# A change to a kernel

A Trainium2 kernel in raw Bass. Each change is traced through the code before it is run; then its result is given, and at the end why.

## The inputs

From the reference program:

~~~python
kernel_name = 'mk_xattn_ffn_d1_seqx_r2_d04bd8'
~~~

The reference program's inputs, by name, type and shape:

~~~text
x: float32 [4, 2048, 512]
ctx_768: float32 [4, 77, 384]
L0_xattn_Wq: float32 [512, 512]
L0_xattn_bq: float32 [512]
L0_xattn_Wk: float32 [384, 512]
L0_xattn_bk: float32 [512]
L0_xattn_Wv: float32 [384, 512]
L0_xattn_bv: float32 [512]
L0_xattn_Wo: float32 [512, 512]
L0_xattn_bo: float32 [512]
L0_ffn_expert_embeddings: float32 [8, 512]
L0_ffn_first_linear: float32 [8, 1024, 512]
L0_ffn_second_linear: float32 [8, 512, 1024]
~~~

## The kernel

This version passes the check below. Parts that the changes do not touch are left out, as marked.

~~~python
from contextlib import ExitStack
import numpy as np
import concourse.bass as bass
from concourse import mybir
F32 = mybir.dt.float32
F16 = mybir.dt.float16
BF16 = mybir.dt.bfloat16
I32 = mybir.dt.int32
U32 = mybir.dt.uint32
ALU = mybir.AluOpType
ACT = mybir.ActivationFunctionType
AX_X = mybir.AxisListType.X
RMAX = bass.bass_isa.ReduceOp.max
P = 128
# ... lines 15 to 26 left out
E, I, CAP = 8, 1024, 1024
# ... lines 28 to 42 left out
PRODUCTS = ((1, 0), (2, 0), (5, 0), (6, 0), (1, 1), (7, 0),
# ... lines 44 to 48 left out
LOADS = "l_k l_wq l_v l_wo l_em l_b3 l_w1 l_w2"
FROM_PE = "early tx q s pv o t2 lg pos inv w1p gT f1 f2 prod"
FROM_ACT = ("kvf n1 hi kb0 xTh qf low e phi of x1T bend pick ex w1hi w2hi xn xhi hhi part thi")
FROM_DVE = ("v zero amax scale fact bos lo kb1 own embc lns lna seed1 normv raw mx "
            "cl sm r xTl x1 l2s l2a seed2 lgc dd mask pm sx gd put pickv acc up idx w1x w2x w1y w1s w2s w1lo w2lo "
# ... lines 54 to 73 left out
def xattn_moe(nc, x, ctxT, wq, bq, wk, bk, wv, bv, wo, bo, embT, w1T, w2T, out, xrow):
    ctx = ExitStack()
    with ctx:
# ... lines 77 to 79 left out
        def size_of(shape, dt):
            return (int(np.prod(shape[1:])) * (2 if dt in (F16, BF16) else 4) + 31) // 32 * 32
# ... lines 82 to 197 left out
        stage1 = sb("stage1", [P, 4096], F32)
# ... lines 199 to 223 left out
        S = {n: ctx.enter_context(nc.semaphore(n))
             for n in " ".join((LOADS, FROM_PE, FROM_ACT, FROM_DVE, FROM_POOL)).split() + rings}
# ... lines 226 to 244 left out
        quarter = lambda i, j: stage1[:, :].rearrange("p (c n) -> p c n", c=4)[:, 2 * j:2 * j + 2, D * i:D * i + D]
# ... lines 246 to 283 left out
        def sum_of(n):
            if not 0 <= n < len(PRODUCTS):
                return None
            p, j = PRODUCTS[n]
            return (11, j) if p == 2 else (12, j) if p == 3 else (22, j) if p == c22_at(j) else None
        order_of = []
        for n, (p, j) in enumerate(PRODUCTS + ((0, 0), (0, 0))):
# ... lines 291 to 297 left out
        sums_at = [sum_of(n) for n in range(len(PRODUCTS)) if sum_of(n)]
        parts_at = [product for product in PRODUCTS if product[0] in (1, 6, 7)]
        def m_count(e, p, j):
            return len(PRODUCTS) * (e - 1) + PRODUCTS.index((p, j)) + 1
# ... lines 302 to 306 left out
            i, half = c // 10 - 1, c % 10 - 1
            return hT[:, a, 4 * i + j, D * half:D * half + D]
        def w1_count(e, n=7):
            return 4 + 7 * (e - 1) + n if e else 4
        rows = lambda table, e, s: bass.IndirectOffsetOnAxis(table[:, 8 * e + s:8 * e + s + 1].bitcast(U32), 0)
        def w_parts(e, m, k):
            dst = w1s if m == 1 else w2s
            return [dst[:, a].rearrange("p c n -> p (c n)")[:, k * 1024:(k + 1) * 1024] for a in range(2)]
        def attention_done(eng):
            eng.wait_ge(S["sx"], len(RG))
            eng.wait_ge(S["st_s0"], 16 * 3)
            eng.wait_ge(S["st_s1"], 16 * 2)
            eng.wait_ge(S["x1T"], T)
            eng.wait_ge(S["olo"], 2 * NG)
            eng.wait_ge(S["o"], T)
            eng.wait_ge(S["lg"], T)
            eng.wait_ge(S["ex"], len(RG))
            eng.wait_ge(S["pn"], T)
            eng.wait_ge(S["pT0"], 16 * NG)
            eng.wait_ge(S["pT1"], 16 * NG)
            eng.wait_ge(S["pv"], 2 * NG)
            eng.wait_ge(S["l2a"], T)
            for i in range(XO):
                eng.wait_ge(S[f"st{i}"], 32 * ((T - 1 - i) // XO + 1))
        def sync(sp):
            def load_x(t):
                if RT + XT <= t < T:
                    sp.wait_ge(S["n1"], t - XT + 1)
                if RT <= t < T:
                    sp.dma_start(xt[:, t % XT, :], x_t[t]).then_inc(S[f"l_x{t % XT}"], 16)
            def load_r(t):
                if RT <= t < T:
                    sp.wait_ge(S["x1"], t - RT + 1)
                if 0 <= t < T:
                    sp.dma_start(xr[:, t % RT, :], x_t[t]).then_inc(S[f"l_r{t % RT}"], 16)
            def load_s(t):
                if 10 <= t < T:
                    sp.wait_ge(S["lns"], t - 1)
                if 8 <= t < T:
                    sp.dma_start(xs[:, t % 2, :], x_t[t]).then_inc(S[f"l_s{t % 2}"], 16)
            def store_o(t):
                if 0 <= t < T:
                    sp.wait_ge(S["x1"], t + 1)
                    sp.dma_start(o_t[t], x1[:, t % XO, :]).then_inc(S[f"st{t % XO}"], 16)
            def store_x(t):
                if 0 <= t < T:
                    sp.wait_ge(S["x1"], t + 1)
                    sp.dma_start(xr_t[t][:, 0:D], x1[:, t % XO, :]).then_inc(S[f"st{t % XO}"], 16)
            def store_s(R):
                t0, t1 = r_span[R]
                sp.wait_ge(S["gd"], R + 1)
                sp.dma_start(xrow.rearrange("(t p) c -> p t c", p=P)[:, t0:t1, D:XR],
                             stt[:, R % 2, 0:t1 - t0, :]).then_inc(S[f"st_s{R % 2}"], 16)
            def p_T(t):
                if not 0 <= t < T:
                    return
                G, j = divmod(t, TG)
                if G >= 2:
                    sp.wait_ge(S["pv"], 2 * (G - 1))
                sp.wait_ge(S["plo"], t + 1)
                sp.dma_start_transpose(pT[:, G % 2].rearrange("p a c n -> p (a c) n")[:, :, j * P:(j + 1) * P],
                                       ph[:, t % 2].rearrange("p a n -> p (a n)")).then_inc(S[f"pT{t % 2}"], 16)
            def values_place(b, k):
                if not (0 <= b < B and 0 <= k < len(pieces)):
                    return
                n, c, h, lo, hi = pieces[k]
                if k == 0:
                    sp.wait_ge(S["vz"], b + 1)
                    sp.wait_ge(S["lo"], 3)
                sp.dma_start(vb[lo - P * c:hi - P * c, b, :, n, (h % 4) * DH:(h % 4) * DH + DH],
                             vsh[lo - NKV * h:hi - NKV * h, :, b, DH * head_at(h):DH * (head_at(h) + 1)]
                             ).then_inc(S[f"vb{b}"], 16)
            def load_w(e, m):
                st, w, n = (stage1, w1T, 4) if m == 1 else (stage2, w2T, 8)
                if e:
                    sp.wait_ge(S[f"w{m}lo"], 4 * e if m == 2 else w1_count(e - 1))
                elif m == 1:
                    sp.wait_ge(S["pv"], 2 * ((B - 1) * TPB // TG))
                    sp.wait_ge(S["s"], (B - 1) * TPB)
                else:
# ... lines 387 to 392 stand in the diff
                if p == 0 and e == 1:
                    sp.wait_ge(S["f1"], f1_count(0, 15))
                elif p == 0:
                    sp.wait_ge(S["prod"], m_count(e - 1, 3, 3))
                sp.dma_start_transpose(xS[:, 0:12, p * P:(p + 1) * P], xh[z][:, 0:1536]).then_inc(S[f"xT{z}"], 16)
            def sums_T(e, p):
                z = p % 2
                sp.wait_ge(S["tlo"], 4 * (e - 1) + p + 1)
                sp.dma_start_transpose(xS[:, 12:28, p * P:(p + 1) * P],
                                       xh[z][:, 1536:3584]).then_inc(S[f"xT{2 + z}"], 16)
            sp.dma_start(ctxs[:, :, :], ctxT.rearrange("(c p) n -> p c n", p=P)).then_inc(S["l_k"], 16)
            sp.dma_start(wkf[:, :, :], wk.rearrange("(c p) n -> p c n", p=P)).then_inc(S["l_k"], 16)
            sp.dma_start(bks[:, :], bk).then_inc(S["l_k"], 16)
            sp.dma_start(bqs[:, :], bq).then_inc(S["l_k"], 16)
            load_r(0)
            load_r(1)
            sp.dma_start(wqf[:, :, :], wq.rearrange("(c p) n -> p c n", p=P)).then_inc(S["l_wq"], 16)
            load_r(2)
            load_r(3)
            sp.dma_start(wvf[:, :, :], wv.rearrange("(c p) n -> p c n", p=P)).then_inc(S["l_v"], 16)
            sp.dma_start(bvrow[:, :], bv).then_inc(S["l_v"], 16)
            load_r(4)
            load_x(5)
            load_x(6)
            load_x(7)
            sp.dma_start(embs[:, :, :], embT.rearrange("(c p) n -> p c n", p=P)).then_inc(S["l_em"], 16)
            load_s(8)
            load_s(9)
            sp.dma_start(bos[:, :], bo.partition_broadcast(P)).then_inc(S["l_wo"], 16)
            wo_j = wo.rearrange("(j g d) n -> j d g n", j=4, g=4)
            for j in range(4):
                sp.dma_start(wof[DH * j:DH * (j + 1), :, :], wo_j[j]).then_inc(S["l_wo"], 16)
            for h in range(-7, T):
                p_T(h + 4)
                if h + 14 >= RT + XT:
                    load_x(h + 14)
                if h >= 1:
                    load_r(h + 4)
                for t in stats_at(h + 1):
                    load_s(t)
                if -5 <= h <= -3:
                    for k in range(9 * (h + 5), 9 * (h + 6)):
                        values_place(0, k)
                if h == -2:
                    sp.wait_ge(S["made"], 5)
                    sp.wait_ge(S["bor"], 1)
                    for i in range(3):
                        sp.dma_start(bo3[i:i + 1, :], bot[0:1, i, :]).then_inc(S["l_b3"], 16)
                store_x(h)
                store_o(h)
                b, beat = (h + 18) // 16, (h + 18) % 16
                if 1 <= b < B:
                    values_place(b, 2 * beat)
                    values_place(b, 2 * beat + 1)
                if h == 50:
                    load_w(0, 1)
                if h == 56:
                    load_w(0, 2)
                if h in (22, 38, 54):
                    store_s((h - 22) // 16)
            store_s(3)
            store_s(4)
            load_w(1, 1)
            for e in range(1, E):
                load_w(e, 2)
                raw_T(e, 0)
                raw_T(e, 1)
                sums_T(e, 0)
                raw_T(e, 2)
                sums_T(e, 1)
                raw_T(e, 3)
# ... lines 464 to 470 stand in the diff
                t0, t1 = x_batch[b]
                n = t1 - t0
                y, v, h, mean = rs1[:, t0:t1], nw[:, 0, 0:n], nw[:, 1, 0:n], mv1[:, t0:t1, 0]
                pool.wait_ge(S["seed1"], b - 1)
                chain.up(pool.tensor_scalar(mean, mean, -1.0, None, ALU.mult))
                yield
                yield from newton(v, y, h, y, 3)
                pool.wait_ge(S["chain"], chain.n)
                pool.tensor_tensor(mean, mean, y, ALU.mult).then_inc(S["normp"], 1)
                yield
            def newton(v, y, h, o, times, done=None):
                for _ in range(times):
                    if chain.n:
                        pool.wait_ge(S["chain"], chain.n)
                    chain.up(pool.tensor_tensor(h, y, y, ALU.mult))
                    yield
                    pool.wait_ge(S["chain"], chain.n)
                    chain.up(pool.tensor_tensor(h, h, v, ALU.mult))
                    yield
                    pool.wait_ge(S["chain"], chain.n)
                    chain.up(pool.tensor_scalar(h, h, -0.5, 1.5, ALU.mult, ALU.add))
                    yield
                    pool.wait_ge(S["chain"], chain.n)
                    ins = pool.tensor_tensor(o, h, y, ALU.mult)
                    if done is None:
                        chain.up(ins)
                    else:
                        ins.then_inc(S[done], 1)
                    yield
            def norm2_pool(R):
                n = RG[R]
                v, y, h, o = nw2[:, 0, 0:n], nw2[:, 1, 0:n], nw2[:, 2, 0:n], stt[:, R % 2, 0:n, 0]
                pool.wait_ge(S["seed2"], R + 1)
                yield from newton(v, y, h, y, 2)
                yield from newton(v, y, h, o, 1, "n2p")
            def q_lo(G, g):
                if 0 <= G < NG:
                    pool.wait_ge(S["qf"], 4 * G + g + 1)
                    pool.tensor_tensor(qT[:, G % 2, 1, g, :], partq[:, g % 2, :], qT[:, G % 2, 0, g, :],
                                       ALU.subtract).then_inc(S["qlo"], 1)
            def o_lo(G, half):
                if 0 <= G < NG:
                    pool.wait_ge(S["of"], 2 * G + half + 1)
                    pool.tensor_tensor(o_both(G, 1, half), parto[:, half, :], o_both(G, 0, half),
                                       ALU.subtract).then_inc(S["olo"], 1)
            def p_norm(t):
                if not 0 <= t < T:
                    return
                if t < 2:
                    pool.wait_ge(S["kb0"], 2)
                    pool.wait_ge(S["kb1"], 6)
                    pool.wait_ge(S["lo"], 3)
                    pool.memset(ph[:, t, :, KALL:NCH * P], 0.0).then_inc(S["pz"], 1)
                pool.wait_ge(S["r"], t + 1)
                pool.tensor_scalar(rr[:, t % 2, :], rr[:, t % 2, :], PSC, None, ALU.mult).then_inc(S["rs"], 1)
                pool.wait_ge(S["rs"], t + 1)
                pool.tensor_tensor(heads(t), heads(t), rr[:, t % 2, :].unsqueeze(2).to_broadcast([P, HEADS, NKV]),
                                   ALU.mult).then_inc(S["pn"], 1)
            def p_lo(t):
                if 0 <= t < T:
                    pool.wait_ge(S["phi"], t + 1)
                    pool.tensor_tensor(ph[:, t % 2, 1, 0:KALL], sd[:, t % SDB, :], ph[:, t % 2, 0, 0:KALL],
                                       ALU.subtract).then_inc(S["plo"], 1)
            def bias_rows():
                pool.wait_ge(S["bos"], 1)
                for i in range(3):
                    if i:
                        pool.wait_ge(S["chain"], chain.n)
                    ins = pool.tensor_copy(bot[0:1, i, :], bos[0:1, :])
                    if i == 2:
                        ins.then_inc(S["bor"], 1)
                        return
                    k = chain.up(ins)
                    pool.wait_ge(S["chain"], k)
                    chain.up(pool.tensor_tensor(bos[0:1, :], bos[0:1, :], bot[0:1, i, :], ALU.subtract))
            def all_max(n, order):
                pool.wait_ge(S["amax"], order)
                pool.partition_all_reduce(scr[:, 10 + n:11 + n], scr[:, n:n + 1], P, RMAX).then_inc(S["allmax"], 1)
            def weight_max(e, m):
                n = w_scale(e, m)
# ... lines 551 to 566 left out
                    pool.wait_ge(S["xlo"], 8)
                if e or s >= 4:
                    pool.wait_ge(S["y"], 8 * e + s - 3)
                pool.indirect_dma_start(og[:, s % 4, :], None, out, rows(gix, e, s), bounds_check=N - 1,
                                        oob_is_err=False).then_inc(S[f"g_o{s % 4}"], 16)
            def row_sums(e, p):
                q = 4 * (e - 1) + p
                b11, b21 = xg[:, p, 0:256], xg[:, p, 256:512]
                b12, b22 = xg[:, p + 4, 0:256], xg[:, p + 4, 256:512]
                pool.wait_ge(S["xlo"], 8 + 2 * (q + 1))
                pool.tensor_tensor(b11, b12, b11, ALU.subtract).then_inc(S["tsum"], 1)
                pool.wait_ge(S["tsum"], 4 * q + 1)
                pool.tensor_tensor(b12, b22, b12, ALU.subtract).then_inc(S["tsum"], 1)
                pool.wait_ge(S["tsum"], 4 * q + 2)
                pool.tensor_tensor(b22, b22, b11, ALU.subtract).then_inc(S["tsum"], 1)
                pool.wait_ge(S["tsum"], 4 * q + 3)
                pool.tensor_tensor(b21, b21, b22, ALU.subtract).then_inc(S["tsum"], 1)
            def scatter(e, s):
                pool.wait_ge(S["y"], 8 * e + s + 1)
                pool.indirect_dma_start(out, rows(idx, e, s), ys[:, s % 4, :], None, bounds_check=N - 1,
                                        oob_is_err=False).then_inc(S[f"sc{s % 4}"], 16)
            pool.memset(warm[:, :], 0.0).then_inc(S["made"], 1)
            pool.wait_ge(S["made"], 1)
            pool.partition_all_reduce(warm[:, 1:2], warm[:, 0:1], P, RMAX).then_inc(S["made"], 1)
            pool.memset(identf[:, :], 0.0)
            pool.memset(onesh[:, :], 1.0).then_inc(S["made"], 1)
            pool.wait_ge(S["made"], 3)
            pool.affine_select(out=identf[:, :], in_=identf[:, :], compare_op=ALU.not_equal, fill=1.0, base=0,
                               pattern=[[-1, P]], channel_multiplier=1).then_inc(S["made"], 1)
            pool.memset(onesf[:, :], 1.0)
            pool.memset(onesb[:, :], 1.0)
            pool.memset(bo3[:, :], 0.0)
            pool.affine_select(out=trih[:, :], in_=onesh[:, :], compare_op=ALU.is_ge, fill=0.0, base=0,
                               pattern=[[1, P]], channel_multiplier=-1)
            pool.memset(orow[:, :], 1.0)
            pool.memset(stt[:, :, :, :].rearrange("p a b c -> p (a b c)"), 0.0).then_inc(S["made"], 1)
            for b in range(B):
                pool.memset(vb[:, b].rearrange("p a c k -> p (a c k)").bitcast(F32), 0.0).then_inc(S["vz"], 1)
            pool.wait_ge(S["zero"], 1)
            all_max(0, 1)
            all_max(1, 2)
            q_lo(0, 0)
            q_lo(0, 1)
            q_lo(0, 2)
            q_lo(0, 3)
            first = iter(())
            second = iter(())
            for h in range(-7, T):
                G, half = divmod(h, 2)
                Q, part = divmod(h + 9, 2)
                if h == -7:
                    all_max(3, 3)
                    all_max(2, 4)
                if h == -3:
                    bias_rows()
                for b in range(2, len(XB)):
                    if h == seed_at(b) + 1:
                        first = norm_pool(b)
                if h == -5:
                    steps(first, 99)
                if h in (16, 32, 48, 61):
                    second = norm2_pool({16: 0, 32: 1, 48: 2, 61: 3}[h])
                if h == 61:
                    steps(second, 99)
                p_norm(h + 5)
                steps(first, 4)
                steps(second, 2)
                q_lo(Q, 2 * part)
                steps(first, 3)
                o_lo(G + 1, half)
                q_lo(Q, 2 * part + 1)
                steps(first, 9)
                steps(second, 2)
                p_lo(h + 5)
            attention_done(pool)
            pool.wait_ge(S["idx"], 2)
            for s in range(8):
                gather_x(0, s)
            weight_max(0, 2)
            for e in range(E):
# ... lines 647 to 652 stand in the diff
                    weight_max(e + 1, 1)
                    for p in range(4):
                        row_sums(e + 1, p)
                for s in range(8):
                    scatter(e, s)
                    if s < 4:
                        gather_o(e, s + 4)
                    if e + 1 < E and s == 3:
                        weight_max(e + 1, 2)
            for z in range(4):
                pool.wait_ge(S[f"sc{z}"], 32 * E)
        def scalar(act):
            def keys_bias(g):
                act.wait_ge(S["early"], g + 1)
                act.activation(kf[:, g, :], bS[g % 2][:, 0:B * NKV], ACT.Identity,
                               bias=bks[:, g:g + 1]).then_inc(S["kvf"], 1)
            def values_copy(b):
                act.wait_ge(S["early"], 6 + b if b < 2 else 7 + b)
                act.copy(vf[0:NKV, b, :], (bS[2 + b] if b < 2 else bA[0])[0:NKV, :]).then_inc(S["kvf"], 1)
            def keys_place(j):
                src = ksh[32 * j:32 * j + 32, 0, :].rearrange("p (g b k) -> p g b k", g=4, b=B)
                for b in range(B):
                    ins = act.copy(kbv(b, 0)[32 * j:32 * j + 32, :, j, :], src[:, :, b, :])
                ins.then_inc(S["kb0"], 1)
            def ln1_apply(t):
                if not 0 <= t < T:
                    return
                if t in (0, 2):
                    act.wait_ge(S["normv"], t // 2 + 1)
                for b in range(2, len(XB)):
                    if t == x_batch[b][0]:
                        act.wait_ge(S["normp"], b - 1)
                if t >= 2:
                    act.wait_ge(S["tx"], t - 1)
                if t < RT:
                    act.wait_ge(S[f"l_r{t}"], 16)
                else:
                    act.wait_ge(S[f"l_x{t % XT}"], x_count(t))
                src = xr[:, t, :] if t < RT else xt[:, t % XT, :]
                act.activation(xnf[:, t % 2, :], src, ACT.Identity, scale=rs1[:, t:t + 1],
                               bias=nm1[:, t:t + 1]).then_inc(S["n1"], 1)
            def tx_hi(t):
                if not 0 <= t < T:
                    return
                G, j = divmod(t, TG)
                if G >= 2 and j == 0:
                    act.wait_ge(S["q"], 4 * (G - 1))
                act.wait_ge(S["tx"], t + 1)
                act.copy(xnT[:, G % 2, 0:4, j * P:(j + 1) * P],
                         bT[:, :].rearrange("p (k n) -> p k n", k=4)).then_inc(S["xTh"], 1)
            def q_hi(G, g):
                if not 0 <= G < NG:
                    return
                n = 4 * G + g
                src = bA[q_bank(G, g)][:, 0:GW]
                if n == 0:
                    act.wait_ge(S["fact"], 1)
                if G >= 2 and g == 0:
                    act.wait_ge(S["s"], TG * (G - 1))
                act.wait_ge(S["q"], n + 1)
                act.activation(qT[:, G % 2, 0, g, :], src, ACT.Identity, bias=bqt[:, g:g + 1])
                if n >= 2:
                    act.wait_ge(S["qlo"], n - 1)
                act.activation(partq[:, g % 2, :], src, ACT.Identity, bias=bqt[:, g:g + 1]).then_inc(S["qf"], 1)
            def s_min(t):
                if 0 <= t < T:
                    act.wait_ge(S["cl"], t + 1)
                    act.activation(sd[:, t % SDB, :], sd[:, t % SDB, :], ACT.Relu, scale=-1.0).then_inc(S["low"], 1)
            def s_exp(t):
                if not 0 <= t < T:
                    return
                if t == 0:
                    act.wait_ge(S["fact"], 2)
                act.wait_ge(S["low"], t + 1)
                act.activation(sd[:, t % SDB, :], sd[:, t % SDB, :], ACT.Exp, scale=lim[:, 4:5]).then_inc(S["e"], 1)
            def p_hi(t):
                if not 0 <= t < T:
                    return
                if t < 2:
                    act.wait_ge(S["pz"], t + 1)
# ... lines 733 to 784 left out
            def w_hi(e, m, k):
                n = w_scale(e, m)
                st = stage1 if m == 1 else stage2
# ... lines 788 to 801 left out
            def left_hi(e, n):
# ... lines 803 to 805 left out
                elif n == 0:
                    act.wait_ge(S["prod"], m_count(e - 1, 3, 3))
# ... lines 808 to 829 left out
            def part_out(e, p, j):
# ... lines 831 to 833 left out
                act.wait_ge(S["prod"], m_count(e, p, j))
# ... lines 835 to 840 left out
            def last_hi(e, j):
                act.wait_ge(S["prod"], m_count(e, 4, j))
# ... lines 843 to 957 left out
            for e in range(1, E):
# ... lines 959 to 975 left out
                for n, (p, j) in enumerate(PRODUCTS):
# ... lines 977 to 991 left out
        def tensor(pe):
# ... lines 993 to 1186 left out
            def ffn1(e, n, part=None):
# ... lines 1188 to 1192 left out
                if n == 0 and part != 1:
                    pe.wait_ge(S["w1lo"], 4)
# ... lines 1195 to 1207 left out
            def product(e, p, j):
                bank = hb[{2: 2, 3: 3, 5: 3}.get(p, j % 2)]
                if p == 1 and j == 0:
                    pe.wait_ge(S["w1lo"], w1_count(e, 3))
                    pe.wait_ge(S["xT0"], 32 * e)
                    pe.wait_ge(S["xT1"], 32 * e)
                if p == 5 and j == 0:
                    pe.wait_ge(S["w1lo"], w1_count(e))
# ... lines 1216 to 1236 left out
                ins.then_inc(S["prod"], 1)
# ... lines 1238 to 1331 left out
            for e in range(E):
                if e:
                    for p, j in PRODUCTS:
# ... lines 1335 to 1337 left out
        def vector(dve):
# ... lines 1339 to 1600 left out
                k = then(dve.tensor_tensor(gw[:, 0:n, 1], gw[:, 0:n, 0], ex[:, 0:n], ALU.mult))
                yield
                dve.wait_ge(S["v"], k)
                k = then(dve.tensor_tensor(flat(own_pm), flat(oh[:, 0:n]), gates2, ALU.mult))
                yield
                dve.wait_ge(S["v"], k)
                dve.tensor_tensor(stt[:, R % 2, 0:n, 2:2 + E], own_pm[:, :, 0, :], own_pm[:, :, 1, :],
                                  ALU.add).then_inc(S["gd"], 1)
                yield
                dve.wait_ge(S["mask"], R + 1)
                k = then(dve.tensor_reduce(cumr[:, :], mask[:, 0:n, :].rearrange("p j e -> p e j"), AX_X, ALU.add))
                yield
            def ranking(R):
                n = RG[R]
                pos = bM[:, 128:128 + n * E].rearrange("p (j e) -> p j e", j=n)
                dve.wait_ge(S["v"], v.n)
                dve.wait_ge(S["pos"], R + 1)
                then(dve.tensor_tensor(cumh[:, :], cumh[:, :], cumr[:, :], ALU.add))
                dve.tensor_tensor(pm[:, 0:n, 0, :], oh[:, 0:n, 0, :], pos, ALU.mult)
                dve.tensor_tensor(pm[:, 0:n, 1, :], oh[:, 0:n, 1, :], pos, ALU.mult).then_inc(S["pm"], 1)
                yield
                dve.wait_ge(S["pm"], R + 1)
                k = then(dve.tensor_reduce(pk[:, 0:n, :], pm[:, 0:n, :, :], AX_X, ALU.add))
                yield
                dve.wait_ge(S["v"], k)
                k = then(dve.tensor_scalar(pi[:, 0:n, :], pk[:, 0:n, :], -1.0, None, ALU.add))
                yield
                dve.wait_ge(S["v"], k)
                then(dve.tensor_scalar(hc[:, 1, 0:n, :], pi[:, 0:n, :], 7, None, ALU.bitwise_and))
                then(dve.tensor_scalar(hc[:, 0, 0:n, :], pi[:, 0:n, :], 3, None, ALU.arith_shift_right))
                yield
                if R >= 2:
                    dve.wait_ge(S["pick"], TG * sum(TG * G < r_span[R - 2][1] for G in act_ones))
                dve.wait_ge(S["v"], v.n)
                k = then(dve.tensor_copy(hcf[:, 0:n, :], hc[:, 1, 0:n, :]))
                then(dve.tensor_copy(rowf[:, R % 2, 0:n, :], hc[:, 0, 0:n, :]))
                yield
                dve.wait_ge(S["v"], v.n)
                dve.scalar_tensor_tensor(colf[:, R % 2, 0:n, :], ef[:, 0:n, :], 8.0, hcf[:, 0:n, :], ALU.mult,
                                         ALU.add).then_inc(S["sx"], 1)
                yield
            def value(G):
                R = span_of[TG * G]
                j0 = TG * G - r_span[R][0]
                col = colf[:, R % 2, j0:j0 + TG, :].rearrange("p j k -> p (j k)")
                if G >= 4:
                    dve.wait_ge(S["inv"], G - 3)
                dve.wait_ge(S["sx"], R + 1)
                dve.tensor_tensor(put[:, G % 4].rearrange("p j k n -> p (j k) n"),
                                  iota[:, 0:64].unsqueeze(1).to_broadcast([P, 2 * TG, 64]),
                                  col.unsqueeze(2).to_broadcast([P, 2 * TG, 64]), ALU.is_equal).then_inc(S["put"], 1)
            def late_onehot(G):
                t0 = TG * G
                R = span_of[t0]
                j0 = t0 - r_span[R][0]
                for j in range(TG):
                    row = rowf[:, R % 2, j0 + j, :]
                    for k in range(2):
                        ins = dve.tensor_scalar(pick[:, G % 4, j, k, :], iota[:, :], row[:, k:k + 1],
                                                local[:, (t0 + j) % TPB:(t0 + j) % TPB + 1], ALU.is_equal, ALU.mult)
                ins.then_inc(S["pickv"], 1)
            def add_slots(groups):
                b = groups[0] * TG // TPB
                if groups[0] and groups[0] % (TPB // TG) == 0:
                    dve.wait_ge(S["up"], b)
                dve.wait_ge(S["inv"], groups[-1] + 1)
                dve.tensor_tensor(acc[:, :], bM[:, 256:320], acc[:, :], ALU.add).then_inc(S["acc"], len(groups))
            def next_batch(G):
                if (G + 1) * TG % TPB == 0 and G < NG - 1:
                    dve.wait_ge(S["acc"], G + 1)
                    k = then(dve.tensor_scalar(top[:, :], acc[:, :], 0.0, float(SEQ), ALU.is_gt, ALU.mult))
                    dve.wait_ge(S["v"], k)
                    dve.tensor_tensor(acc[:, :], acc[:, :], top[:, :], ALU.add).then_inc(S["up"], 1)
            def last_slots():
                dve.wait_ge(S["inv"], NG)
                dve.wait_ge(S["v"], v.n)
                dve.scalar_tensor_tensor(idx[:, :], bS[1][:, 0:64], -1.0, top[:, :], ALU.mult,
                                         ALU.add).then_inc(S["idx"], 1)
                dve.wait_ge(S["idx"], 1)
                dve.tensor_scalar(gix[:, :], idx[:, :], float(N - 1), None, ALU.min).then_inc(S["idx"], 1)
# ... lines 1681 to 1688 stand in the diff
                dve.wait_ge(S["v"], j)
                dve.tensor_reduce(scr[:, n:n + 1], amxs[m], AX_X, ALU.max).then_inc(S[f"w{m}x"], 1)
                yield
            def first_max():
                one, r0 = xs[0:1, 0, 0:P], scr[0:1, 14:15]
                dve.memset(one, 1.0)
                dve.wait_ge(S["w1p"], 1)
                k = then(dve.tensor_reduce(r0, bS[0][0:1, 0:P], AX_X, ALU.max))
                yield
                dve.wait_ge(S["v"], k)
                dve.tensor_scalar(r0.bitcast(I32), r0.bitcast(I32), 0x7F800000, None,
                                  ALU.bitwise_and).then_inc(S["w1y"], 1)
                yield
            def weight_scale(e, m):
                n = w_scale(e, m)
                first = e == 0 and m == 1
                r, mm = bS[0][:, 0:1] if first else scr[:, 10 + n:11 + n], scr[:, 20 + n:21 + n]
                if first:
                    dve.wait_ge(S["w1p"], 2)
                else:
                    dve.wait_ge(S[f"w{m}r"], e if m == 1 else e + 1)
                k = then(dve.tensor_scalar(mm.bitcast(I32), r.bitcast(I32), 0x7F800000, None, ALU.bitwise_and))
                dve.wait_ge(S["v"], k)
                k = then(dve.tensor_scalar(mm, mm, 2.0 ** -100, 2.0 ** -5, ALU.max, ALU.mult))
                dve.wait_ge(S["v"], k)
                dve.tensor_copy(scr[:, 50 + n:51 + n], mm)
                dve.reciprocal(scr[:, 40 + n:41 + n], mm).then_inc(S[f"w{m}s"], 1)
            def w_lo(e, m, k):
                n = w_scale(e, m)
                st = stage1 if m == 1 else stage2
                hi, lo = w_parts(e, m, k)
                dve.wait_ge(S[f"w{m}hi"], 4 * e + k + 1)
                dve.scalar_tensor_tensor(lo, st[:, k * 1024:(k + 1) * 1024], scr[:, 40 + n:41 + n], hi, ALU.mult,
                                         ALU.subtract).then_inc(S[f"w{m}lo"], 1)
            def turn_first(s):
                dve.wait_ge(S["xhi"], s + 1)
                cols = slice(s * P, (s + 1) * P)
                dve.tensor_tensor(xT[:, 4:8, cols], yb[(s + 1) % 4].rearrange("p (k n) -> p k n", k=4),
                                  xT[:, 0:4, cols], ALU.subtract).then_inc(S["xlo"], 1)
            def left_lo(e, n):
                p, c = CONVERTED[n], w_scale(e, 1)
                dve.wait_ge(S["w1hi"], w1_count(e, n + 1))
                dve.scalar_tensor_tensor(left_s[p][:, 1], left[p], scr[:, 40 + c:41 + c], left_s[p][:, 0], ALU.mult,
                                         ALU.subtract).then_inc(S["w1lo"], 1)
            def weight_sum(e, n):
                k = 4 * (e - 1) + n
                a11, a12, a21, a22 = left[1], left[2], left[7], left[4]
                if n == 0:
                    dve.wait_ge(S["w1lo"], w1_count(e, 3))
                else:
                    dve.wait_ge(S["wsum"], k)
                if n == 0:
                    ins = dve.scalar_tensor_tensor(a22, a21, 1.0, a22, ALU.mult, ALU.add)
                elif n == 1:
                    ins = dve.scalar_tensor_tensor(a21, a11, 1.0, a21, ALU.mult, ALU.subtract)
                elif n == 2:
                    ins = dve.scalar_tensor_tensor(a11, a22, 1.0, a11, ALU.mult, ALU.subtract)
                else:
                    ins = dve.scalar_tensor_tensor(a12, a12, 1.0, a11, ALU.mult, ALU.subtract)
                ins.then_inc(S["wsum"], 1)
            def raw_lo(e, p):
                q, z = 4 * (e - 1) + p, p % 2
                dve.wait_ge(S["xhi"], 8 + 2 * q + 1)
                dve.scalar_tensor_tensor(xh[z][:, 768:1280], xg[:, p, 0:D], 1.0, xh[z][:, 0:512], ALU.mult,
                                         ALU.subtract).then_inc(S["xlo"], 1)
                dve.wait_ge(S["xhi"], 8 + 2 * q + 2)
                dve.scalar_tensor_tensor(xh[z][:, 1280:1536], xg[:, p + 4, 256:D], 1.0, xh[z][:, 512:768], ALU.mult,
                                         ALU.subtract).then_inc(S["xlo"], 1)
            def sums_lo(e, p):
                q, z = 4 * (e - 1) + p, p % 2
                halves = xh[z][:, 1536:3584].rearrange("p (h a n) -> p h a n", h=2, a=2)
                dve.wait_ge(S["thi"], q + 1)
                dve.scalar_tensor_tensor(halves[:, 1], xg[:, p:p + 5:4, 0:D], 1.0, halves[:, 0], ALU.mult,
                                         ALU.subtract).then_inc(S["tlo"], 1)
            def sum_up(e, c, j):
                dve.wait_ge(S["part"], u_count(e, {11: 1, 12: 6, 22: 7}[c], j))
                dve.wait_ge(S["prod"], m_count(e, {11: 2, 12: 3, 22: c22_at(j)}[c], j))
                v = running[:, part_of[c], j % 2, :]
                dve.tensor_tensor(v, hb[2 if c == 11 else 3][:, :], v, ALU.add).then_inc(S["sum"], 1)
            def sum_lo(e, c, j):
# ... lines 1769 to 1942 left out
            late_onehot(27)
            last = choice(4)
            steps(last, 3)
            value(28)
            value(29)
            steps(last, 99)
            steps(ranking(4), 99)
            value(30)
            value(31)
            late_onehot(30)
            last_slots()
            for k in range(4):
                w_lo(0, 1, k)
            weights = weight_max(0, 2)
            steps(weights, 1)
            turn_first(0)
            turn_first(1)
            for n in range(8):
                h_lo(0, n, 0)
                if n == 0:
                    turn_first(2)
                elif n % 2:
                    turn_first(3 + n // 2)
            turn_first(7)
            steps(weights, 9)
            gates(0)
            for n in range(16):
                h_lo(0, n, 1 if n < 8 else None)
                if n == 3:
                    weight_scale(0, 2)
                    gate_scale(0)
                if n in (5, 7, 9, 11):
                    w_lo(0, 2, (n - 5) // 2)
                if n == 14:
                    steps(weight_max(1, 1), 9)
            for e in range(1, E + 1):
                if e == E:
                    for s in range(8):
                        y_row(E - 1, s)
                    break
                weight_scale(e, 1)
                if e == 1:
                    raw_lo(1, 0)
                raw_lo(e, 1)
                sums_lo(e, 0)
                raw_lo(e, 2)
                y_row(e - 1, 0)
                sums_lo(e, 1)
                raw_lo(e, 3)
                for n in range(3):
                    left_lo(e, n)
                y_row(e - 1, 1)
                weight_sum(e, 0)
                sums_lo(e, 2)
                weight_sum(e, 1)
                sums_lo(e, 3)
                y_row(e - 1, 2)
                weight_sum(e, 2)
                weight_sum(e, 3)
                weights = weight_max(e, 2)
                steps(weights, 2)
                left_lo(e, 3)
                y_row(e - 1, 3)
                steps(weights, 9)
                left_lo(e, 4)
                y_row(e - 1, 4)
                left_lo(e, 5)
                left_lo(e, 6)
                y_row(e - 1, 5)
                y_row(e - 1, 6)
                gates(e)
                y_row(e - 1, 7)
                weights = weight_max(e + 1, 1) if e + 1 < E else iter(())
                for n, (p, j) in enumerate(PRODUCTS):
                    if n and PRODUCTS[n - 1][0] == 4:
                        sum_lo(e, 21, PRODUCTS[n - 1][1])
                    if sum_of(n):
                        sum_up(e, *sum_of(n))
                    if sum_of(n - 2):
                        sum_lo(e, *sum_of(n - 2))
                    if n == 1:
                        weight_scale(e, 2)
                        gate_scale(e)
                    if (p, j) in ((6, 1), (1, 2), (6, 2), (1, 3)):
                        steps(weights, 1)
                    if (p, j) == (6, 3):
                        steps(weights, 9)
                    if p == 3 and j < 3:
                        w_lo(e, 2, j)
                    if p == 4 and j == 3:
                        w_lo(e, 2, 3)
                sum_lo(e, 12, 3)
                if e + 1 < E:
                    raw_lo(e + 1, 0)
        block = ctx.enter_context(nc.Block())
        @block.sync
        def _(sp):
            sync(sp)
        @block.gpsimd
        def _(pool):
            gpsimd(pool)
        @block.scalar
        def _(act):
            scalar(act)
        @block.tensor
        def _(pe):
            tensor(pe)
        @block.vector
        def _(dve):
            vector(dve)
def build(nc, arrays):
    aps = {}
    for name, a in arrays.items():
        aps[name] = nc.dram_tensor(name, a.shape, mybir.dt.from_np(a.dtype), kind="ExternalInput").ap()
    out = nc.dram_tensor("out_0_dram", (N, D), F32, kind="ExternalOutput").ap()
    xrow = nc.dram_tensor("xrow_dram", (N, XR), F32).ap()
    xattn_moe(nc, *[aps[k] for k in ("x", "ctxT", "wq", "bq", "wk", "bk", "wv", "bv", "wo", "bo", "embT", "w1T",
                                     "w2T")], out, xrow)
def layout(inputs):
    g = {k: np.asarray(v) for k, v in inputs.items()}
    c = np.ascontiguousarray
    return {
        "x": c(g["x"].reshape(N, D)),
        "ctxT": c(g["ctx_768"].transpose(2, 0, 1).reshape(CK, B * NKV)),
        "wq": c(g["L0_xattn_Wq"]),
        "bq": c(g["L0_xattn_bq"].reshape(4, P).T),
        "wk": c(g["L0_xattn_Wk"]),
        "bk": c(g["L0_xattn_bk"].reshape(4, P).T),
        "wv": c(g["L0_xattn_Wv"]),
        "bv": c(g["L0_xattn_bv"].reshape(1, D)),
        "wo": c(g["L0_xattn_Wo"]),
        "bo": c(g["L0_xattn_bo"]),
        "embT": c(g["L0_ffn_expert_embeddings"].T),
        "w1T": c(g["L0_ffn_first_linear"].transpose(0, 2, 1)),
        "w2T": c(g["L0_ffn_second_linear"].transpose(0, 2, 1)),
    }
def kernel(**inputs):
    import concourse.bacc as bacc
    from concourse.bass_utils import run_bass_kernel_spmd
    nc = bacc.Bacc("TRN2", target_bir_lowering=False, num_devices=1)
    arrays = layout(inputs)
    build(nc, arrays)
    r = run_bass_kernel_spmd(nc, [arrays], core_ids=[0])
    return r.results[0]["out_0_dram"].reshape(B, SEQ, D)
~~~

## The check

Each version is built for the chip and then run in the instruction-level simulator with its race detector on. The run must end, and the outputs must be finite and agree with the reference within bounds. A version can fail by a data race, a semaphore race, a deadlock, NaN or inf, wrong values, a read of memory that it has not written, or a refusal by the build. The simulator fills memory that was never written with NaN and refuses most reads of bytes that still belong to an earlier tile.

## Change 1, to the kernel above

~~~diff
--- before.py
+++ after.py
@@ -387,6 +387,12 @@
                     sp.wait_ge(S["q"], 4 * NG)
                 sp.dma_start(st[:, :].rearrange("p (c n) -> p c n", c=n),
                              w[e].rearrange("(c p) n -> p c n", p=P)).then_inc(S[f"l_w{m}"], 16)
+            def w1_piece(e, k):
+                if k == 0:
+                    sp.wait_ge(S["w1lo"], w1_count(e - 1))
+                else:
+                    sp.wait_ge(S["prod"], m_count(e - 1, *PRODUCTS[3 * k]))
+                sp.dma_start(stage1[:, k * 1024:(k + 1) * 1024], w1T[e][k * P:(k + 1) * P, :]).then_inc(S["l_w1"], 16)
             def raw_T(e, p):
                 z = p % 2
                 sp.wait_ge(S["xlo"], 8 + 2 * (4 * (e - 1) + p + 1))
@@ -464,7 +470,8 @@
                 sums_T(e, 2)
                 sums_T(e, 3)
                 if e + 1 < E:
-                    load_w(e + 1, 1)
+                    for k in range(4):
+                        w1_piece(e + 1, k)
         def gpsimd(pool):
             chain = Count(S["chain"])
             def norm_pool(b):
@@ -647,6 +654,8 @@
                 if e + 1 < E:
                     for s in (0, 4, 1, 5, 2, 6, 3, 7):
                         gather_x(e + 1, s)
+                if e:
+                    pool.wait_ge(S["prod"], m_count(e, 7, 1))
                 for s in range(4):
                     gather_o(e, s)
                 if e + 1 < E:
@@ -1681,8 +1690,11 @@
             def weight_max(e, m):
                 st = stage1 if m == 1 else stage2
                 n = w_scale(e, m)
-                dve.wait_ge(S[f"l_w{m}"], 16 * (e + 1))
+                if e < 2 or m == 2:
+                    dve.wait_ge(S[f"l_w{m}"], 16 * (e + 1))
                 for k in range(4):
+                    if e >= 2 and m == 1:
+                        dve.wait_ge(S["l_w1"], 32 + 64 * (e - 2) + 16 * (k + 1))
                     j = then(dve.tensor_reduce(amxs[m][:, k:k + 1], st[:, k * 1024:(k + 1) * 1024], AX_X, ALU.max,
                                                apply_absolute_value=True))
                     yield
~~~

### Trace

1. The diff, in order.
 - sync: new `w1_piece(e, k)` loads stage1 columns k*1024 to k*1024+1023 from `w1T[e]` rows k*P to k*P+127, adding 16 to `l_w1`. Piece 0 waits on `w1lo`, the others on `prod`.
 - sync: for e + 1 < E, `load_w(e + 1, 1)` becomes four `w1_piece(e + 1, k)` calls.
 - gpsimd: for e >= 1, a wait on `prod` at `m_count(e, 7, 1)` before `gather_o`.
 - vector: `weight_max(e, 1)` with e >= 2 waits per piece, at 32 + 64*(e-2) + 16*(k+1). Experts 0 and 1 and m == 2 keep 16*(e+1).

2. Shapes and bytes. The old load put chunk c of `w[e].rearrange("(c p) n -> p c n", p=P)` into columns c*1024 onward, since stage1 is [P, 4096] and n is 4. Piece k takes rows k*128 to k*128+127, 1024 wide, to the same columns. Each piece is [128, 1024] F32 on both sides, with no cast and no transpose, which is legal on the sync queue. Four pieces cover 512 rows and 4096 columns.

3. Does a piece overwrite stage1 while expert e still reads it? Piece 0 of expert e+1 waits `S["w1lo"], w1_count(e)`; for e = 1 that is 4 + 0 + 7 = 11. The count is reached by `left_lo(1, 6)`, the vector engine's last conversion. Each `left_lo` first waits `S["w1hi"], w1_count(e, n + 1)`, so the scalar conversions are behind it, and `weight_sum(e, 3)` is waited for by number only within its own chain, but it comes before the later `left_lo` calls that read the summed blocks. The old load used this same count. Pieces 1 to 3 follow piece 0's wait on the same sequencer, so they inherit it.

4. Counts of `l_w1`. Expert 0 adds 16 and expert 1 adds 16 through `load_w`, so 32 in total. Expert 2 adds four times 16, to 96; expert 7 ends at 32 + 64*6 = 416. The vector waits for e = 2 are 48, 64, 80, 96; for e = 4, 176, 192, 208, 224; for e = 7, 368, 384, 400, 416. The totals agree, so no wait is out of reach by arithmetic.

5. Can the new waits form a cycle? The sync queue holds pieces of expert e+1 after `sums_T(e, 3)`, with all transposes and `load_w(e, 2)` for expert e already issued. Piece 1 needs the product at `PRODUCTS[3]`, which is (6, 0); pieces 2 and 3 need the seventh and tenth. The vector engine first steps the generator at (6, 1), then at (1, 2), (6, 2), (1, 3). The full order of PRODUCTS is left out, so the exact trips cannot be listed. The first six printed entries contain none of the four stepping points, so the first block is at trip 6 or later. Piece 0 has no product to wait for, and piece 1 needs only trip 3. Nothing printed shows a loop.

6. The gpsimd wait. In iteration e the queue has gather_x(e+1, ...), then the wait for product (7, 1) of expert e, then `gather_o(e, 0..3)`. The inputs of expert e's products, its `row_sums` and `weight_max(e, 1)` among them, were issued in iteration e-1, ahead of this wait, and so was `weight_max(e, 2)`. `y_row(e, ...)`, which uses og, runs on the vector engine after the products loop of e. `weight_max(e + 1, 1)` on gpsimd follows and feeds only `weight_scale(e + 1, 1)`. The wait delays without closing a cycle.

7. Does a wait of the vector engine identify its piece? At e = 2, the wait for 48 is meant to mean "piece 0 has landed", with `l_w1` at 32 before. Pieces 0 and 1 add to one semaphore. Piece 1 is issued after the sync engine sees product (6, 0) of expert 1; no line between `w1_piece(2, 0)` and `w1_piece(2, 1)` waits on `l_w1`. So is piece 0 complete when piece 1 is issued, by some other chain? Product (6, 0) would have to depend on a consumer of piece 0. The only printed consumer is `weight_max(2, 1)`, whose first step runs at trip (6, 1), later than trip 3. Product (6, 0) therefore gives elapsed time but no order after piece 0's completion.

8. What this permits. The Trainium skill's DMA page says a DMA's increment of 16 is up to sixteen separate +1 writes by engines that finish independently, that completion is not first-in-first-out per issuing engine, and that two transfers in flight on one semaphore let a wait pass early. Here each piece has 128 partitions, so k = 16. With fifteen increments of piece 0 and one of piece 1, `l_w1` is 48 and `tensor_reduce` of stage1 columns 0 to 1023 starts while one engine's eight partitions are still being written.

9. The middle waits. The wait for 64 covers pieces 0 and 1, and piece 2 goes out after the seventh product. By then no printed line makes piece 1 complete: its step is at (1, 2), and a product at index 6 cannot be shown to follow that. Sync holds no wait on `l_w1` at all. The wait for 80 is exposed to piece 3 likewise. The wait for 96 is the full total and safe within expert 2; expert 3's pieces come after `w1lo` for expert 2, which follows `weight_scale(2, 1)` and hence that wait.

10. Other semaphores for contrast: `l_x`, `l_r`, `l_s` and `st` are split into one per slot, and `product` waits for a multi-transfer one such as `xT0` at `32 * e`, the full sum. The new partial waits on `l_w1` take neither form. Further readers of `l_w1` may sit in omitted lines and are not judged.

11. Ranking. Layout, counts, overwrite order and progress hold on the printed lines. The partial waits of 48, 64 and 80 can be met by increments of differing pieces. A resulting read-write race on stage1 is the same fault's consequence; the wait itself is the first thing to be flagged, during expert 1's products. In a run with kind timing the values would be right, so the race detector is what should report it. The forecast is a semaphore race on `l_w1`.

Verdict before the run: it fails with a semaphore race (chance of passing: 12 in 100).

### Result

The version failed with a semaphore race.

~~~text
SemaphoreRace: DVE (I-22738) waits for semaphore $106 l_w1 >= 48, which can be met by SP (I-1110) (incremented it to 48) and also by SP (I-1114) (incremented it to 80): on hardware the wait may pass after either.
~~~

## Trying a fix

Steps 7 to 9 found it: piece 0 of expert 2 brings l_w1 to 48, and piece 2, issued at the seventh product, brings it to 80. Nothing orders piece 2 after piece 0's completion. Each later piece needs a wait on sync for the total before it.

~~~diff
--- before.py
+++ after.py
@@ -393,4 +393,5 @@
                 else:
                     sp.wait_ge(S["prod"], m_count(e - 1, *PRODUCTS[3 * k]))
+                    sp.wait_ge(S["l_w1"], 32 + 64 * (e - 2) + 16 * k)
                 sp.dma_start(stage1[:, k * 1024:(k + 1) * 1024], w1T[e][k * P:(k + 1) * P, :]).then_inc(S["l_w1"], 16)
             def raw_T(e, p):
~~~

For expert 2 sync waits for 48, 64 and 80 before pieces 1, 2 and 3, so increments beyond each partial wait follow the ones it counts. Piece 0 of the next expert already follows the full total through w1lo. No semaphore is added, and sync waits only for its own issued transfers, so no cycle appears. The remaining risk is a second fault in the later products or in omitted readers of l_w1, hidden by the early stop. Chance of passing: 86 in 100.

The patched version passed the check.

The run confirms that ordering the pieces frees the check of this race; the patched version was not run on a chip. The patch cures the fault and keeps the pieces and partial waits, but gives up having several pieces in flight together. One semaphore per piece would be another place to mend. That piece 0 of the next expert follows the full total through `w1lo` rests on the vector engine's own order: its wait for that total, in `weight_max(e, 1)`, stands ahead of the `left_lo` calls of expert e that bring `w1lo` to `w1_count(e)`. Only that the stepping calls run the generator to its end rests on left-out lines, the body of `steps` and the rest of PRODUCTS.

## Why change 1 failed

The rule comes from the message and the Trainium skill's DMA page: a wait below the full total must not be open to increments of different transfers in flight on one semaphore. An increment that the wait does not count is safe when it is ordered after the wait, or after the increments that the wait counts.

Before the change, one `load_w(e, 1)` carried the whole expert, the vector engine waited for its full `16 * (e + 1)`, and the next load came only after `w1lo`.

A chip would be harmed: each piece's 16 increments finish independently, so the first partial wait can be met before piece 0 has landed, and `tensor_reduce` may read old bytes of `stage1` (not run).

The trace in hindsight. The forecast was right. Step 7 decided it, by finding no wait on `l_w1` between the pieces and no product that depends on piece 0's consumer; step 8 gave 32 + 15 + 1 = 48. Two clauses do not hold as written, though the forecast does not rest on them. Step 3 says that `weight_sum(e, 3)` is waited for within its own chain, but the last printed wait on `wsum` for expert e is `4 * (e - 1) + 3`, the count before it. Step 7 calls `weight_max(2, 1)` the only printed consumer, but `left_lo` and `weight_sum` of expert 2 very likely read the same bytes through `left`; they run after `weight_scale(2, 1)`, so its finding stands. Step 4's totals recount: 96 for expert 2 and 416 for expert 7.

The trace took piece 1 as the rival; the message names the increment to 80, likely piece 2, under the same missing order. Step 7's "later than trip 3" holds, since none of the stepping points is among the first six printed entries. That `(6, 1)` is the first of them is a guess, as the rest of PRODUCTS is left out. Step 6 on `y_row` rests on a body not printed. The failing run names only the wait for 48, so it does not settle those for 64 and 80; the patched version keeps all three and orders the pieces for each. Its pass also bears out step 5: the product waits closed no cycle there.

To carry over. When one DMA is split into pieces that share a semaphore, check that each partial wait, or the completion of the pieces it counts, is ordered before the next piece is issued, or that the wait takes the full total of all pieces in flight.
